# A change to a kernel

A Trainium2 kernel in raw Bass. Each change is traced through the code before it is run; then its result is given, and at the end why.

## The inputs

From the reference program:

~~~python
kernel_name = 'mk_perceiver_d2_seqx_r4_4dc64f'
~~~

The reference program's inputs, by name, type and shape:

~~~text
x: float32 [16, 64, 256]
ctx_1024: float32 [16, 1601, 256]
L0_xattn_Wq: float32 [256, 256]
L0_xattn_bq: float32 [256]
L0_xattn_Wk: float32 [256, 256]
L0_xattn_bk: float32 [256]
L0_xattn_Wv: float32 [256, 256]
L0_xattn_bv: float32 [256]
L0_attn_in_proj_w: float32 [1024, 256]
L0_attn_in_proj_b: float32 [1024]
L0_attn_conv_w: float32 [512, 1, 4]
L0_attn_conv_b: float32 [512]
L0_attn_x_proj_w: float32 [48, 512]
L0_attn_dt_proj_w: float32 [512, 16]
L0_attn_dt_proj_b: float32 [512]
L0_attn_A_log: float32 [512, 16]
L0_attn_D_param: float32 [512]
L0_attn_out_proj_w: float32 [256, 512]
L0_attn_out_proj_b: float32 [256]
L0_ffn_W_fc: float32 [1024, 256]
L0_ffn_W_proj: float32 [256, 1024]
L1_xattn_Wq: float32 [256, 256]
L1_xattn_bq: float32 [256]
L1_xattn_Wk: float32 [256, 256]
L1_xattn_bk: float32 [256]
L1_xattn_Wv: float32 [256, 256]
L1_xattn_bv: float32 [256]
L1_xattn_Wo: float32 [256, 256]
L1_xattn_bo: float32 [256]
L1_attn_Wq: float32 [256, 256]
L1_attn_bq: float32 [256]
L1_attn_Wk: float32 [256, 256]
L1_attn_bk: float32 [256]
L1_attn_Wv: float32 [256, 256]
L1_attn_bv: float32 [256]
L1_attn_Wo: float32 [256, 256]
L1_attn_bo: float32 [256]
L1_attn_Wtq: float32 [2, 256]
L1_attn_btq: float32 [2]
L1_attn_Wfq: float32 [256, 2]
L1_attn_bfq: float32 [256]
L1_ffn_gate_w: float32 [256, 8]
L1_ffn_gate_b: float32 [8]
L1_ffn_w1: float32 [8, 256, 256]
L1_ffn_b1: float32 [8, 256]
L1_ffn_w2: float32 [8, 256, 256]
L1_ffn_b2: float32 [8, 256]
~~~

## The kernel

This version passes the check below. Parts that the changes do not touch are left out, as marked.

~~~python
from contextlib import ExitStack
import numpy as np
import concourse.bass as bass
from concourse import mybir
F32 = mybir.dt.float32
F32R = mybir.dt.float32r
BF16 = mybir.dt.bfloat16
U32 = mybir.dt.uint32
ALU = mybir.AluOpType
ACT = mybir.ActivationFunctionType
AX = mybir.AxisListType
P = 128
B, L, D = 16, 64, 256
LK = 1601
TOK = B * L
TILES = TOK // P
KD = D // P
HALF = 512
EPS = 1e-5
NEG = -3.0e38
# ... lines 21 to 23 left out
SC_W = [min(HALF, LK - c * HALF) for c in range(4)]
DI, DS, DTR, KC = 512, 16, 16, 4
CH = DI // P
FF = 1024
FM = FF // P
H, DH = 16, 16
HG = P // DH
DV = DH + 1
E, TOPK = 8, 2
COLS = {}
# ... lines 34 to 36 left out
    COLS[_name] = (_n, _w)
    _n += _w
NCOLS = _n
ROWV = {n: i for i, n in enumerate(("bv0", "outb", "bq4", "bk4", "bv4", "bo4", "bv5", "bo5", "bfq"))}
# ... lines 41 to 43 left out
def tools(nc, ctx):
    def sb(name, shape, dt=F32):
        return ctx.enter_context(nc.sbuf_tensor(name, shape, dt))
    def ps(name, shape=(P, HALF), dt=F32):
        return ctx.enter_context(nc.psum_tensor(name, list(shape), dt))
    def sem(name):
        return ctx.enter_context(nc.semaphore(name))
    return sb, ps, sem
def col(k, name, i=0):
    a, _ = COLS[name]
    return k.cols[:, a + i:a + i + 1]
def rowvec(k, name):
    return k.rows[:, ROWV[name], :]
# ... lines 57 to 65 stand in the diff
def load_rest(e, k, i, r):
    for rows in (slice(0, 64), slice(64, REST)):
# ... lines 68 to 73 stand in the diff
    for kt in parts:
        i = e.matmul(dst, k.w_in[:, kt, at:at + P], k.xT[:, kt, h * HALF:(h + 1) * HALF], start=kt == 0, stop=kt == 1)
    return i
def xb(k, n):
    if n % 4 >= 2:
# ... lines 79 to 85 stand in the diff
        spare = k.xn[:, :, :].rearrange("p t d -> p (t d)")
        wqT = spare[:, 0:KD * (D + 1)].rearrange("p (c n) -> p c n", c=KD)
        qcol = spare[:, 3 * D:3 * D + KD]
        qconst = spare[:, 3 * D + KD:3 * D + KD + 1]
        qraw = spare[:, 4 * D:4 * D + TILES]
        wqk = k.wq0
        qkT = sb("qkT", [P, KD, TOK])
        qbk = sb("qbk", [P, TILES])
        cT, cN, cR, s_dT, s_dN = k.cT, k.cN, k.cR, k.s_dT, k.s_dN
        prob = [sb(f"prob{r}", [P, LK]) for r in range(2)]
# ... lines 96 to 103 left out
        S = ps("S", [P, 4 * HALF])
        tps = [ps(f"ptp{i}") for i in range(2)]
# ... lines 106 to 117 stand in the diff
        s_ex = sem("a_ex")
        s_tp = sem("a_tp")
# ... lines 120 to 122 left out
        s_on = sem("a_on")
        s_ot = sem("a_ot")
# ... lines 125 to 131 stand in the diff
        rstd = sb("a_rstd", [P, TILES])
        s_n0 = sem("a_n0")
        s_r0 = sem("a_r0")
        s_x0 = sem("a_x0")
        s_t0 = sem("a_t0")
        s_e0 = sem("a_e0")
# ... lines 138 to 143 left out
        s_in = sem("a_in")
        s_xb = sem("a_xb")
# ... lines 146 to 158 stand in the diff
            for i in range(2, TILES + 1):
                if i < TILES:
                    e.wait_ge(s_sc, i - 1)
                    load_columns(e, k, i, i % 2)
                if i >= 3:
                    e.wait_ge(s_pv, i - 2)
                load_rows(e, k, i - 1, (i - 1) % 2)
                load_rest(e, k, i - 1, (i - 1) % 2)
# ... lines 167 to 213 stand in the diff
                    e.wait_ge(s_te, 4 * i + g - 1)
                for c in groups[g]:
# ... lines 216 to 234 stand in the diff
                if g == 0:
                    e.wait_ge(s_on, i)
                if g == 3:
                    e.wait_ge(k.s_dR[r], 32 * (i // 2 + 1))
                for c in groups[g]:
                    for b in range(2):
                        v = cN[r][:, b, c, :] if c < ROWS else cR[r][:, b, :]
                        j = e.matmul(O[64 * b:64 * b + 64, 0:D], pT[0:n_keys(c), c, 64 * b:64 * b + 64], v,
                                     start=c == 0, stop=c == ROWS)
                return j
            def weighted(i):
# ... lines 246 to 248 left out
                for c in range(KD):
                    j = e.transpose(X[:, c * P:(c + 1) * P], on[:, c * P:(c + 1) * P], k.ident[:, :])
# ... lines 251 to 258 left out
            def turn_normed(n):
                dst = (bank[0], bank[1], tps[0], tps[1])[n]
                e.wait_ge(s_xn, 2 * n + 2)
                if n < 2:
                    e.wait_ge(s_ex, TILES)
                else:
                    e.wait_ge(s_te, 4 * TILES - 3 + n)
                for u in range(2):
                    for c in range(KD):
                        j = e.transpose(dst[:, (2 * u + c) * P:(2 * u + c + 1) * P],
                                        k.xn[:, 2 * n + u, c * P:(c + 1) * P], k.ident[:, :])
                j.then_inc(s_tn, 1)
            def begin_scan_layer(n, parts=range(KD)):
                if n == 0:
                    e.wait_ge(k.s_wi, 16)
                    e.wait_ge(s_xT, 2)
# ... lines 275 to 291 stand in the diff
                if i > TILES:
                    begin_scan_layer(0, [0])
# ... lines 294 to 297 left out
                if i < TILES:
                    scores(i)
# ... lines 300 to 304 left out
                if i <= TILES:
                    e.wait_ge(s_dN[(i - 1) % 2], 16 * ((i - 1) // 2 + 1))
                    for g in range(2):
                        values(i - 1, g)
                        turn(i - 1, g + 2)
                    values(i - 1, 2)
                    values(i - 1, 3).then_inc(s_pv, 1)
            begin_scan_layer(1)
            turn_normed(2)
# ... lines 314 to 336 stand in the diff
                e.wait_ge(s_mx, i + 1)
                e.activation(prob[i % 2][:, :], S[:, 0:LK], ACT.Exp, bias=nbias[:, :], scale=scale,
                             accum_out=total[i % 2][:, :]).then_inc(s_ex, 1)
            def root(g):
                ts = slice(NORMED[g][0], NORMED[g][-1] + 1)
                e.wait_ge(s_ln, 3 * g + 2)
                e.activation(sd[:, ts], veps[:, ts], ACT.Sqrt).then_inc(s_sd, 1)
            def move_normed(n):
                e.wait_ge(s_tn, n + 1)
# ... lines 346 to 370 stand in the diff
                    if i > 2:
                        e.wait_ge(s_wv, i - 2)
                    e.activation(onT[:, :, :], X[:, 0:D].rearrange("p (c n) -> p c n", c=KD), ACT.Copy
# ... lines 374 to 382 left out
            def keep_block(n):
                e.wait_ge(s_in, n + 1)
                e.wait_ge(s_tn, n + 1)
                e.activation(xb(k, n), bank[n + 2], ACT.Identity, bias=col(k, "inb", n)).then_inc(s_xb, 1)
            keep_block(0)
            root(2)
            keep_block(1)
            move_normed(2)
# ... lines 391 to 431 stand in the diff
                e.wait_ge(s_qr, 2 * half + 3)
                e.tensor_scalar(qbk[:, at], qraw[:, at], qconst, scale, ALU.add, ALU.mult).then_inc(s_q0, 1)
            def evacuate(i, g):
                e.wait_ge(s_tp, 4 * i + g + 1)
                if g == 0:
                    e.wait_ge(s_pv, i)
                n, c0 = len(groups[g]), groups[g][0]
                rows = n_keys(c0)
                e.tensor_copy(pT[0:rows, c0:c0 + n, :],
                              tps[g % 2][0:rows, 0:n * P].rearrange("p (c n) -> p c n", n=P)).then_inc(s_te, 1)
            def maximum(i):
                e.wait_ge(s_sc, i + 1)
                e.reduce_max(mx[:, :], S[:, 0:LK], AX.X).then_inc(s_m1, 1)
                e.wait_ge(s_m1, i * 2 + 1)
                e.wait_ge(s_q0, 1 + i // 4)
                e.tensor_scalar(full_max[:, :], mx[:, :], scale, qbk[:, i:i + 1], ALU.mult, ALU.add
                                ).then_inc(s_m1, 1)
                e.wait_ge(s_m1, i * 2 + 2)
                e.wait_ge(s_ex, i)
                e.tensor_scalar(nbias[:, :], full_max[:, :], -1.0, qbk[:, i:i + 1], ALU.mult, ALU.add
                                ).then_inc(s_mx, 1)
            def deviations(g):
                ts = slice(NORMED[g][0], NORMED[g][-1] + 1)
                e.wait_ge(s_st, NORMED[g][-1] + 1)
                for t in NORMED[g]:
                    j = e.bn_aggr(mv[:, t, :], k.stats[:, t, :])
                j.then_inc(s_ln, 1)
                e.wait_ge(s_ln, 3 * g + 1)
                e.tensor_scalar(veps[:, ts], mv[:, ts, 1], EPS, None, ALU.add).then_inc(s_ln, 1)
            def normalise(g):
                ts = slice(NORMED[g][0], NORMED[g][-1] + 1)
                e.wait_ge(s_sd, g + 1)
                e.reciprocal(rstd[:, ts], sd[:, ts]).then_inc(s_ln, 1)
                e.wait_ge(s_ln, 3 * g + 3)
# ... lines 466 to 479 stand in the diff
                    maximum(i)
                if i == TILES - 1:
                    deviations(0)
                if i >= 2:
                    e.wait_ge(s_wv, i - 1)
                    e.tensor_tensor(k.x[:, i - 2, :], k.x[:, i - 2, :], X[:, D:2 * D], ALU.add).then_inc(s_xa, 1)
                if i <= TILES:
                    for g in (2, 3):
                        evacuate(i - 1, g)
# ... lines 489 to 493 left out
                if i <= TILES:
# ... lines 495 to 499 left out
                    e.tensor_scalar(on[:, :], O[:, 0:D], rinv[:, :], None, ALU.mult).then_inc(s_on, 1)
# ... lines 501 to 511 left out
def load_states(e, m, g):
# ... lines 513 to 515 left out
    e.dma_start(m.bs[g % SLOTS][:, :, :].rearrange("p n t -> p (n t)"),
                rows.unsqueeze(0).to_broadcast([P, 2 * HALF])).then_inc(m.s_bs[g % SLOTS], 16)
def mamba(nc, k, m, loads):
    with ExitStack() as ctx:
        sb, ps, sem = tools(nc, ctx)
# ... lines 521 to 525 left out
        S = [k.xn[:, 4:8, :].rearrange("p t d -> p (t d)")] + [k.w_in[:, i, :] for i in range(2)]
# ... lines 527 to 529 left out
        T = ps("T", [P, 2 * HALF])
# ... lines 531 to 543 left out
        s_t0 = sem("m_t0")
# ... lines 545 to 562 left out
        s_e0 = sem("n_e0")
# ... lines 564 to 571 left out
        block = ctx.enter_context(nc.Block())
# ... lines 573 to 597 left out
        def _(e):
            loads(e)
            for h in range(2):
                if h == 0:
                    e.wait_ge(s_fa, ac_at["row", 0])
                else:
                    e.wait_ge(s_xe, 1)
                e.dma_start(m.b_dram[h], m.rows[B_AT:B_AT + DS, h * HALF:(h + 1) * HALF]).then_inc(s_bd, 16)
                e.wait_ge(s_bd, 16 * (h + 1))
                if h == 0:
                    for g in range(SLOTS):
                        load_states(e, m, g)
            for g in range(SLOTS, STEPS // 2):
                e.wait_ge(s_bu, 2 * (g - SLOTS) + 2)
                load_states(e, m, g)
        @block.gpsimd
        def _(e):
# ... lines 615 to 630 left out
            for s in range(STEPS):
# ... lines 632 to 638 left out
                if s % DS == 0:
                    e.wait_ge(s_dup, (4, 8, 10, 12)[s // DS])
# ... lines 641 to 645 left out
                e.tensor_tensor(dbu[s % NB][:, :, :], half(m.du, s // DS), row, ALU.mult).then_inc(s_bu, 1)
            e.wait_ge(k.s_rows, 16)
            e.tensor_tensor(k.x[:, :, :], k.x[:, :, :],
                            rowvec(k, "outb").unsqueeze(1).to_broadcast([P, TILES, D]), ALU.add).then_inc(s_xo, 1)
# ... lines 650 to 654 left out
        def _(e):
            by_batch = lambda a: a.rearrange("p (b l) -> p b l", l=L)[:, :, 1:L]
            def gate_part(n):
                c, h = n % CH, n // CH
                e.wait_ge(s_fp, pe_at["in", 8 + n])
                e.activation(m.sres[:, c, h * HALF:(h + 1) * HALF], zp[n % 4], ACT.Silu,
                             bias=col(k, "inb", CH + c)).then_inc(s_fa, 1)
            def keep_block(n):
# ... lines 663 to 665 left out
                e.activation(xb(k, n), zp[n % 4], ACT.Identity, bias=col(k, "inb", n % CH)).then_inc(s_fa, 1)
# ... lines 667 to 797 left out
        def _(e):
# ... lines 799 to 816 left out
            def positive(n):
                e.wait_ge(s_fp, pe_at["dt", n // CH])
                e.wait_ge(s_fa, ac_at["abs", n])
                dst = dq[n % 4] if n >= CH else m.du[:, n, 0:HALF]
# ... lines 821 to 874 left out
            def gate(u, j):
# ... lines 876 to 883 left out
                dst = k.gated[:, 2 * cp + j, :] if h else g
# ... lines 885 to 913 left out
        def _(e):
# ... lines 915 to 921 left out
            def turn(s, b):
                if b == 0:
                    e.wait_ge(s_h, s + 1)
                    e.wait_ge(s_e0, s)
                    if s == 0:
                        e.wait_ge(s_ct, 1)
                        e.wait_ge(s_vo, 2)
                else:
                    e.wait_ge(s_e1, s)
                    e.wait_ge(s_q, dve_before(s))
                for q in (2 * b, 2 * b + 1):
                    for j in range(2):
                        i = e.transpose(T[:, q * Q + j * P:q * Q + (j + 1) * P],
                                        S[s % NS][:, j * HALF + q * P:j * HALF + (q + 1) * P], k.ident[:, :])
                i.then_inc(s_t, 1)
# ... lines 937 to 956 left out
            def project(n):
                if n >= 6:
                    e.wait_ge(s_fa, ac_at[("xb", n - 4) if n < 12 else ("gate", n - 12)])
                project_in(e, k, n, zp[n % 4]).then_inc(s_fp, 1)
# ... lines 961 to 971 left out
            def dt_proj(h):
# ... lines 973 to 978 left out
                for c in range(CH):
                    at = slice(2 * DS * c, 2 * DS * c + DTR)
# ... lines 981 to 1068 left out
SPAN = 32
HC = H * SPAN // P
LEAD = 3
def ffn_and_heads(nc, k):
    beta, thr, spikes = 0.9, 1.0, 5
    scale = float(DH) ** -0.5
    with ExitStack() as ctx:
        sb, ps, sem = tools(nc, ctx)
# ... lines 1077 to 1090 left out
        s_fv = sem("f_dve")
# ... lines 1092 to 1101 left out
        warm = sb("hwarm", [P, 1])
# ... lines 1103 to 1108 left out
        mv = sb("hmv", [P, TILES, 2])
        veps = sb("hveps", [P, TILES])
        sd = sb("hsd", [P, TILES])
        rstd = sb("hrstd", [P, TILES])
        S = k.banks
        T = [ps(f"hT{i}") for i in range(2)]
        O = ps("hO")
        X = ps("hX")
# ... lines 1117 to 1125 left out
        s_sc = sem("h_sc")
        s_mx = sem("h_mx")
        s_sm = sem("h_sm")
        s_ex = sem("h_ex")
# ... lines 1130 to 1145 left out
        block = ctx.enter_context(nc.Block())
# ... lines 1147 to 1183 left out
        def _(e):
            for p in range(QUARTERS):
                e.wait_ge(s_fa, ac_at["v", p])
                if p >= 2:
                    e.wait_ge(k.s_vs[p % 2], 32)
                for b in range(2):
                    e.dma_start(k.vs[64 * b:64 * b + 64, 2 * p:2 * p + 2, :, :],
                                k.vx[64 * (1 - b):64 * (1 - b) + 64, 2 * p:2 * p + 2, :, :]).then_inc(k.s_vs[p % 2], 16)
# ... lines 1192 to 1277 left out
            def project(t):
                ac("x3", t // 2)
                if t >= 1:
                    e.wait_ge(s_b, t)
                else:
                    ve("cvec", 0)
                if t >= LEAD + 3:
                    e.wait_ge(s_xa, t - LEAD - 2)
                for c in range(KD):
                    j = e.matmul(X[:, D:2 * D], k.xT[:, c, t * P:(t + 1) * P], k.w4[0][:, c, :], start=c == 0, stop=c == 1)
                j.then_inc(s_pj, 1)
# ... lines 1289 to 1328 left out
            def turn(t, g):
                e.wait_ge(s_ex, t + 1)
                if 2 * t + g:
                    e.wait_ge(s_te, 2 * t + g)
                if g == 0:
                    ac(*(("v", 3), ("v", 3), ("x3", 3))[min(t, 2)])
                for u in range(4):
                    h = 2 * (4 * g + u)
                    j = e.transpose(T[0][:, u * P:(u + 1) * P], sm[t % 2][:, h:h + 2, :].rearrange("p h n -> p (h n)"),
                                    k.ident[:, :])
                j.then_inc(s_tp, 1)
# ... lines 1340 to 1864 left out
            def chain(ins, *name):
                done(ins, *name)
                own(*name)
# ... lines 1868 to 1986 left out
def phase_and_experts(nc, k, out):
    scale = 1.0 / float(D) ** 0.5
    n_pairs = float(L * L)
    with ExitStack() as ctx:
        sb, ps, sem = tools(nc, ctx)
# ... lines 1992 to 2009 left out
        warm = sb("warm", [P, 1])
        reT = k.reT
        mv = sb("mv5", [P, TILES, 2])
        veps = sb("veps5", [P, TILES])
        sd = sb("sd5", [P, TILES])
        rstd = sb("rstd5", [P, TILES])
# ... lines 2016 to 2036 left out
        s_pe = sem("p_pe")
# ... lines 2038 to 2062 left out
        block = ctx.enter_context(nc.Block())
# ... lines 2064 to 2082 left out
        half = lambda h: slice(HT * h, HT * (h + 1))
        @block.sync
        def _(e):
            for j in range(2 * E):
                n = j - SLOTS_W + 1
                if 0 < n <= ON_DVE:
                    e.wait_ge(s_lo, n)
                elif n > 0:
                    e.wait_ge(s_lp, n - ON_DVE)
                load_matrix(e, k, j)
            tiles = out.rearrange("b l d -> (b l) d").rearrange("(t p) d -> p t d", p=P)
            for h in range(2):
                for g in range(2):
                    e.wait_ge(s_a, 2 * E * (h + 1) + g + 1)
                    t = HT * h + 2 * g
                    e.dma_start(tiles[:, t:t + 2, :], k.x[:, t:t + 2, :]).then_inc(s_out, 16)
            e.wait_ge(s_out, 64)
        @block.tensor
        def _(e):
# ... lines 2102 to 2112 left out
            def project(m):
                for c in range(KD):
                    i = e.matmul(BK[QK[m]][:, :], k.w5[0][:, c, m * P:(m + 1) * P], k.xT[:, c, HALF:TOK], start=c == 0, stop=c == 1)
                done(i, "qk", m)
# ... lines 2117 to 2126 left out
            def scores(h):
                if h:
                    ac("v", 1, 1)
                for u, t in enumerate(tiles_of(h)):
                    for c in range(KD):
                        for b in range(2):
                            q = slice(t * P + 64 * b, t * P + 64 * b + 64)
                            i = e.matmul(BK[SC[h]][64 * b:64 * b + 64, u * L:(u + 1) * L], qT[:, c, q],
                                         k.xT[:, c, q],
                                         start=c == 0, stop=c == 1)
                done(i, "scores", h)
# ... lines 2138 to 2161 left out
            def turn(h):
                ac("exp", h)
                if h:
                    e.wait_ge(s_ct, 1)
                for u, t in enumerate(tiles_of(h)):
                    i = e.transpose(BK[PT[h]][:, u * P:(u + 1) * P], pb[:, t, :], k.ident[:, :])
                done(i, "pT", h)
# ... lines 2169 to 2196 left out
            def product(dst, hi, lo, w_hi, w_lo, first, last):
                for i, (a, b) in enumerate(((hi, w_hi), (hi, w_lo), (lo, w_hi))):
                    ins = e.matmul(dst, a, b, start=first and i == 0, stop=last and i == 2)
# ... lines 2200 to 2205 left out
            def hidden(n, blocks=range(KD)):
# ... lines 2207 to 2212 left out
                for m in blocks:
                    if n:
                        e.wait_ge(s_r, 2 * (n - 1) + m + 1)
                    cols = slice(m * P, (m + 1) * P)
# ... lines 2217 to 2319 left out
        def _(e):
# ... lines 2321 to 2326 left out
            def move(m):
                pe("qk", m)
                done(e.activation(qT[:, m, HALF:TOK], BK[QK[m]][:, :], ACT.Identity, bias=k.bq5[:, m:m + 1]), "qk", m)
# ... lines 2330 to 2352 left out
            def move_normed(h):
                for part in ("hi", "all"):
                    for g in range(2):
                        e.wait_ge(s_tp, 2 * h + g + 1)
                        t = HT * h + 2 * g
                        dst = (k.x_hi if part == "hi" else k.xT)[:, :, t * P:(t + 2) * P]
# ... lines 2359 to 2426 left out
        def _(e):
            for h in range(2):
                e.memset(pb[:, HT * h:HT * (h + 1), :], 0.0).then_inc(s_z, 1)
            for j in range(ON_DVE, 2 * E):
                e.wait_ge(s_hi, j + 1)
                e.tensor_tensor(k.w_lo[j // 2][:, j % 2, :, :], k.raw[j % SLOTS_W][:, :, :],
                                k.w_hi[j // 2][:, j % 2, :, :].bitcast(F32), ALU.subtract).then_inc(s_lp, 1)
        @block.vector
        def _(e):
# ... lines 2436 to 2439 left out
            def chain(ins, *name):
                done(ins, *name)
                e.wait_ge(s_ve, ve_at[name])
# ... lines 2443 to 2494 left out
                chain(e.tensor_scalar(o, o, -NEG, NEG, ALU.mult, ALU.add), "add")
# ... lines 2496 to 2500 left out
                chain(e.tensor_scalar(k.ok, k.ok, -NEG, NEG, ALU.mult, ALU.add), "add", 0)
# ... lines 2502 to 2513 left out
            def denominators(h):
                ac("exp", h)
                ts = half(h)
# ... lines 2517 to 2539 left out
            def normalise(h):
# ... lines 2541 to 2546 left out
                e.tensor_scalar(veps[:, hs], mv[:, hs, 1], EPS, None, ALU.add).then_inc(s_ln, 1)
                e.wait_ge(s_sd, h + 1)
                e.reciprocal(rstd[:, hs], sd[:, hs]).then_inc(s_ln, 1)
# ... lines 2550 to 2661 left out
def perceiver(nc, t, out):
    with ExitStack() as ctx:
        sb, ps, sem = tools(nc, ctx)
        k = Names()
        k.ctx, k.ctxT = t["ctx"], t["ctxT"]
        k.x = sb("x", [P, TILES, D])
        k.xn = sb("xn", [P, TILES, D])
        k.xT = sb("xT", [P, KD, TOK])
        k.ident = sb("ident", [P, P])
        k.cols = sb("cols", [P, NCOLS])
# ... lines 2672 to 2674 left out
        k.causal = sb("causal", [P, L])
        k.masked16 = sb("masked16", [P, L], BF16)
        k.ident16 = sb("ident16", [P, P], BF16)
        k.same_batch = sb("same_batch", [P, P])
        k.diag64 = sb("diag64", [P, L])
        k.iota8 = sb("iota8", [P, E])
# ... lines 2681 to 2683 left out
        k.wg = sb("wg", [P, KD, E])
        k.gateb = sb("gateb", [P, E])
        k.b2 = sb("b2", [E, D])
# ... lines 2687 to 2692 left out
        k.s_w2 = sem("s_w2")
        k.n_w2 = 16 * 7 + 1
        k.s_ws = sem("s_ws")
        k.s_wi = sem("s_wi")
# ... lines 2697 to 2703 stand in the diff
        k.xz = sb("xz", [P, 2, HALF])
        k.w_xp = sb("w_xp", [P, CH, P])
# ... lines 2706 to 2708 left out
        sb1, _, _ = tools(nc, ctx1)
        k.wq0, k.wk0T, k.wv0 = (sb1(n, [P, KD, D]) for n in ("wq0", "wk0T", "wv0"))
        k.cT = [sb1(f"cT{r}", [P, 2, KD, LK]) for r in range(2)]
# ... lines 2712 to 2715 left out
        k.s_dT = [sem(f"a_dT{r}") for r in range(2)]
        k.s_dN = [sem(f"a_dN{r}") for r in range(2)]
        def load_vectors(e, a, b, s):
            e.dma_start(k.rows[:, a:b, :].rearrange("p r d -> p (r d)"),
                        t["rows"][a:b].rearrange("r d -> (r d)").unsqueeze(0).to_broadcast([P, (b - a) * D])
                        ).then_inc(s, 16)
        def early_loads(e):
            e.dma_start(k.w_in[:, :, :], t["w_in"].rearrange("(c p) n -> p c n", p=P)).then_inc(k.s_wi, 16)
            e.dma_start(k.w_xp[:, :, 0:DTR + DS], t["w_xp"][:, 0:DTR + DS].rearrange("(c p) n -> p c n", p=P)
                        ).then_inc(k.s_w2, 16)
            e.dma_start(k.w_xp[:, :, C_AT:C_AT + DS], t["w_xp"][:, DTR + DS:DTR + 2 * DS].rearrange("(c p) n -> p c n", p=P)
                        ).then_inc(k.s_w2, 16)
            for c in range(CH):
                e.dma_start(k.w_dt[2 * DS * c:2 * DS * c + DTR, :], t["w_dt"][:, c * P:(c + 1) * P]).then_inc(k.s_w2, 16)
            e.dma_start(k.w_out[:, :, :], t["w_out"].rearrange("(c p) n -> p c n", p=P)).then_inc(k.s_w2, 16)
            load_vectors(e, 1, NROWS, k.s_rows)
            e.dma_start(k.trig[:, :, :], t["trig"]).then_inc(k.s_w4, 16)
            e.dma_start(k.wfq[1:3, :], t["wfq"]).then_inc(k.s_w5, 16)
            e.dma_start(k.wfq[3:5, :], t["rows"][ROWV["bo5"]:ROWV["bfq"] + 1]).then_inc(k.s_w5, 16)
            e.dma_start(k.btq[:, 0:2], t["btq"].unsqueeze(0).to_broadcast([P, 2])).then_inc(k.s_w5, 16)
# ... lines 2736 to 2788 stand in the diff
        k.w5v = sb4("w5v", [P, KD, D + 3])
        k.w5 = [k.w5v[:, :, 0:D] if i == 2 else sb4(f"w5{i}", [P, KD, D]) for i in range(4)]
# ... lines 2791 to 2800 left out
        k.ok = k.w_xp[:, :, 0:L]
        k.w4 = [sb3(f"w4{i}", [P, KD, D]) for i in range(4)]
        k.c0T = sb3("c0T", [P, KD, TOK])
        k.w_fc = sb3("w_fc", [P, KD, FF])
        k.w_pr = sb3("w_pr", [P, FM, D])
        def late_weights(e):
# ... lines 2807 to 2813 left out
            for c in range(KD):
                e.dma_start(k.c0T[:, c, :].rearrange("p (b n) -> p b n", n=L),
                            t["ctxT"][:, c * P:(c + 1) * P, 0:L].rearrange("b p n -> p b n")).then_inc(k.s_w4, 16)
# ... lines 2817 to 2820 left out
        _, ps, _ = tools(nc, pctx)
        k.banks = [ps(f"hS{i}", [P, 2 * HALF]) for i in range(2)]
        with ExitStack() as mctx:
            sb, _, _ = tools(nc, mctx)
# ... lines 2825 to 2833 left out
        with ExitStack() as wctx:
            sb, _, _ = tools(nc, wctx)
# ... lines 2836 to 2842 left out
        with ExitStack() as ectx:
            sb, _, _ = tools(nc, ectx)
# ... lines 2845 to 2852 left out
    half = DH // 2
# ... lines 2854 to 2858 left out
def layout(inputs):
    a = {n: np.asarray(v) for n, v in inputs.items()}
    T = np.transpose
    cols = [T(a["L0_xattn_bq"].reshape(2, P)), T(a["L0_xattn_bk"].reshape(2, P)),
# ... lines 2863 to 2897 left out
~~~

## The check

Each version is built for the chip and then run in the instruction-level simulator with its race detector on. The run must end, and the outputs must be finite and agree with the reference within bounds. A version can fail by a data race, a semaphore race, a deadlock, NaN or inf, wrong values, a read of memory that it has not written, or a refusal by the build. The simulator fills memory that was never written with NaN and refuses most reads of bytes that still belong to an earlier tile. The race detector takes semaphore waits and drains, with what follows from them, as order. Queue order serves between TensorE's matmuls and transposes, except in the row-tile case below; on another engine it does not order a compute instruction's write after an earlier compute instruction's read, whatever the distance. It also counts as data races, when nothing orders them, two engines on one PSUM bank and 32-partition quadrant, reads included; two matmuls from different row tiles of one tiling mode into one bank and quadrant; and two Pool instructions in which different Q7 cores both read or both write the same 16 partitions, the cores being counted from each operand's start partition. A wait on an engine's compute instruction covers its earlier compute instructions. Most reads of SBUF or PSUM bytes last written under another tensor's name are refused, padding included.

## Change 1, to the kernel above

~~~diff
--- before.py
+++ after.py
@@ -57,9 +57,9 @@
 def tile_stats(e, k, t):
     pick = (lambda a: a[:, t, :]) if isinstance(t, int) else (lambda a: a[:, bass.ds(t, 1), :].squeeze(1))
     return e.bn_stats(pick(k.stats), pick(k.x))
-def load_columns(e, k, i, r):
-    e.dma_start(k.cT[r][:, :, :, :], k.ctxT[2 * i:2 * i + 2].rearrange("b (c p) n -> p b c n", p=P)
-                ).then_inc(k.s_dT[r], 16)
+def load_columns(e, k, i, r, at=slice(0, LK), done=None):
+    e.dma_start(k.cT[r][:, :, :, at], k.ctxT[2 * i:2 * i + 2, :, at].rearrange("b (c p) n -> p b c n", p=P)
+                ).then_inc(done or k.s_dT[r], 16)
 def load_rows(e, k, i, r):
     e.dma_start(k.cN[r][:, :, :, :], k.ctx[2 * i:2 * i + 2, 0:MAIN, :].rearrange("b (p c) d -> p b c d", c=ROWS)
                 ).then_inc(k.s_dN[r], 16)
@@ -68,6 +68,8 @@
         e.dma_start(k.cR[r][rows, :, :], k.ctx[2 * i:2 * i + 2, MAIN + rows.start:MAIN + rows.stop, :].rearrange("b p d -> p b d")
                     ).then_inc(k.s_dR[r], 16)
 NORMED = (range(0, 4), range(4, 7), range(7, 8))
+FIRST = (range(0, 1), range(1, 4), range(4, TILES))
+GROUPS = (range(0, 1), range(1, 2), range(2, 4), range(4, 6), range(6, TILES))
 def project_in(e, k, n, dst, parts=range(KD)):
     c, h = n % CH, n // CH % 2
     at = (n // (2 * CH) * CH + c) * P
@@ -79,7 +81,7 @@
         return k.xz[:, n % 2, :]
     t = 4 * (n // 4) + 2 * (n % 2)
     return k.xn[:, t:t + 2, :].rearrange("p t d -> p (t d)")
-def cross_attention(nc, k, loads):
+def cross_attention(nc, k, first_loads, columns, constants, loads):
     scale = 1.0 / float(D) ** 0.5
     with ExitStack() as ctx:
         sb, ps, sem = tools(nc, ctx)
@@ -106,12 +108,13 @@
         O = ps("O")
         X = ps("X")
         s_pp = sem("a_pp")
-        s_pe = sem("a_pe")
         s_fold = sem("a_fold")
         s_fv = sem("a_fold_dve")
         s_fs = sem("a_fold_act")
         s_qr = sem("a_qr")
         s_q0 = sem("a_q0")
+        s_qa = sem("a_query_act")
+        s_qd = sem("a_query_dve")
         s_sc = sem("a_sc")
         s_m1 = sem("a_m1")
         s_mx = sem("a_mx")
@@ -125,7 +128,7 @@
         s_oe = sem("a_oe")
         s_wv = sem("a_wv")
         s_xa = sem("a_xa")
-        warm = sb("a_warm", [P, 1])
+        warm = sb("a_warm", [P, 2])
         mv = sb("a_mv", [P, TILES, 2])
         veps = sb("a_veps", [P, TILES])
         sd = sb("a_sd", [P, TILES])
@@ -146,13 +149,13 @@
         block = ctx.enter_context(nc.Block())
         bank = [S[:, i * HALF:(i + 1) * HALF] for i in range(4)]
         groups = [range(0, 4), range(4, 8), range(8, 12), range(12, 13)]
-        pblocks = [(m, h) for h in range(2) for m in range(KD)]
         def keys(c):
             return slice(c, c + (P - 1) * ROWS + 1, ROWS) if c < ROWS else slice(MAIN, LK)
         def n_keys(c):
             return P if c < ROWS else REST
         @block.sync
         def _(e):
+            first_loads(e)
             load_rows(e, k, 0, 0)
             load_rest(e, k, 0, 0)
             e.dma_start(k.wv0[:, :, :], k.w_v0.rearrange("(c p) n -> p c n", p=P)).then_inc(k.s_wv, 16)
@@ -167,47 +170,48 @@
             loads(e)
         @block.tensor
         def _(e):
-            e.wait_ge(k.s_const, k.n_ident)
-            def turn_first(half):
-                for t in range(4 * half, 4 * half + 4):
-                    e.wait_ge(s_x0, t + 1)
-                    for c in range(KD):
-                        i = e.transpose(bank[t // 2][:, (2 * (t % 2) + c) * P:(2 * (t % 2) + c + 1) * P],
-                                        prob[half][:, (t % 4) * D + c * P:(t % 4) * D + (c + 1) * P], k.ident[:, :])
-                    if t % 2:
-                        i.then_inc(s_t0, 1)
-            def fold():
+            def keep_busy(n):
+                for i in range(n):
+                    e.transpose(X[:, i % 4 * P:(i % 4 + 1) * P], k.ident[:, :], k.ident[:, :])
+            def turn_query_weights():
+                e.wait_ge(k.s_w0, k.n_w0)
                 for c in range(KD):
                     for r in range(KD):
                         i = e.transpose(O[:, c * D + r * P:c * D + (r + 1) * P], k.wq0[:, r, c * P:(c + 1) * P], k.ident[:, :])
                 i.then_inc(s_fold, 1)
+            def fold_query_bias():
                 for m in range(KD):
                     for c in range(KD):
                         i = e.matmul(tps[1][:, m:m + 1], k.wk0T[:, c, m * P:(m + 1) * P], col(k, "bq0", c),
                                      start=c == 0, stop=c == 1)
                 i.then_inc(s_fold, 1)
-                e.wait_ge(s_fv, 1)
+            def fold():
+                e.wait_ge(s_fs, 1)
                 for r in range(KD):
                     for c in range(KD):
                         i = e.matmul(tps[0][:, r * D:(r + 1) * D], wqT[:, c, r * P:(r + 1) * P], k.wk0T[:, c, :],
                                      start=c == 0, stop=c == 1)
                 i.then_inc(s_fold, 1)
+            def fold_key_bias():
+                e.wait_ge(s_fv, 1)
                 for c in range(KD):
                     i = e.matmul(X[:, 0:D + 1], col(k, "bk0", c).to_broadcast([P, P]), wqT[:, c, :], start=c == 0, stop=c == 1)
                 i.then_inc(s_fold, 1)
-            def project(half):
-                e.wait_ge(s_e0, 2 * half + 2)
-                if half == 0:
-                    e.wait_ge(s_fs, 2)
-                for n in (2 * half, 2 * half + 1):
-                    m, h = pblocks[n]
-                    if n == 1:
-                        turn_first(1)
-                    if n >= 2:
-                        e.wait_ge(s_pe, n - 1)
+            def turn_tokens(g, dst):
+                for u, t in enumerate(GROUPS[g]):
+                    e.wait_ge(s_x0, t + 1)
                     for c in range(KD):
-                        i = e.matmul(tps[n % 2][:, :], wqk[:, c, m * P:(m + 1) * P],
-                                     k.xT[:, c, h * HALF:(h + 1) * HALF], start=c == 0, stop=c == 1)
+                        i = e.transpose(dst[:, (2 * u + c) * P:(2 * u + c + 1) * P],
+                                        prob[t // 4][:, (t % 4) * D + c * P:(t % 4) * D + (c + 1) * P], k.ident[:, :])
+                i.then_inc(s_t0, 1)
+            def project(g, dst):
+                a, n = GROUPS[g][0] * P, len(GROUPS[g]) * P
+                e.wait_ge(s_e0, g + 1)
+                for m in range(KD):
+                    for c in range(KD):
+                        if g == 0 and m == 0 and c == 0:
+                            e.wait_ge(s_fs, 3)
+                        i = e.matmul(dst[m], wqk[:, c, m * P:(m + 1) * P], k.xT[:, c, a:a + n], start=c == 0, stop=c == 1)
                     i.then_inc(s_pp, 1)
             def turn(i, g):
                 if 4 * i + g >= 2:
@@ -216,19 +220,22 @@
                     j = e.transpose(tps[g % 2][0:n_keys(c), (c % 4) * P:(c % 4 + 1) * P], prob[i % 2][:, keys(c)],
                                     k.ident[:, :])
                 j.then_inc(s_tp, 1)
-            def scores(i):
+            def scores(i, chunks=range(4)):
                 r = i % 2
-                e.wait_ge(s_dT[r], 16 * (i // 2 + 1))
+                if i == 0 and chunks[0] == 0:
+                    e.wait_ge(k.s_d0, 16)
+                else:
+                    e.wait_ge(s_dT[r], 16 * (i // 2 + 1))
                 e.wait_ge(s_ex, i)
-                for c, w in enumerate(SC_W):
-                    if i == 0 and c >= 2:
-                        e.wait_ge(s_e0, c + 1)
+                for c in chunks:
+                    w = SC_W[c]
                     for kt in range(KD):
                         for b in range(2):
                             q = i * P + 64 * b
                             j = e.matmul(S[64 * b:64 * b + 64, c * HALF:c * HALF + w], qkT[:, kt, q:q + 64],
                                          cT[r][:, b, kt, c * HALF:c * HALF + w], start=kt == 0, stop=kt == 1)
-                j.then_inc(s_sc, 1)
+                if 3 in chunks:
+                    j.then_inc(s_sc, 1)
             def values(i, g):
                 r = i % 2
                 e.wait_ge(s_te, 4 * i + g + 1)
@@ -275,17 +282,40 @@
                 i = project_in(e, k, n, bank[n + 2], parts)
                 if KD - 1 in parts:
                     i.then_inc(s_in, 1)
-            turn_first(0)
-            e.wait_ge(k.s_w0, k.n_w0)
+            def pair(a, b, n):
+                return [a[:, 0:n], b[:, 0:n]]
+            def side(a, n):
+                return [a[:, 0:n], a[:, n:2 * n]]
+            e.wait_ge(k.s_const, 2)
+            keep_busy(22)
+            turn_query_weights()
+            fold_query_bias()
+            turn_tokens(0, bank[3])
             fold()
-            project(0)
-            e.wait_ge(s_pe, 2)
-            scores(0)
-            project(1)
-            e.wait_ge(s_q0, 2)
-            e.wait_ge(s_pe, 4)
+            project(0, pair(bank[0], bank[1], P))
+            fold_key_bias()
+            e.wait_ge(s_qa, 1)
+            e.wait_ge(s_qd, 1)
+            scores(0, range(0, 2))
+            turn_tokens(1, bank[3][:, D:2 * D])
+            turn_tokens(2, O)
+            e.wait_ge(s_e0, 2)
+            scores(0, range(2, 4))
+            project(1, side(tps[1], P))
+            project(2, side(tps[0], 2 * P))
+            turn_tokens(3, O)
+            e.wait_ge(s_qa, 3)
+            turn_tokens(4, tps[1])
+            e.wait_ge(s_ex, 1)
+            e.wait_ge(s_qd, 3)
+            turn(0, 0)
+            project(3, side(bank[0], 2 * P))
+            project(4, side(bank[1], 2 * P))
+            turn(0, 1)
+            e.wait_ge(s_qa, 5)
+            e.wait_ge(s_qd, 5)
             for i in range(1, TILES + 2):
-                if i <= TILES:
+                if 1 < i <= TILES:
                     e.wait_ge(s_ex, i)
                     for g in range(2):
                         turn(i - 1, g)
@@ -314,23 +344,27 @@
             turn_normed(3)
         @block.gpsimd
         def _(e):
+            constants(e)
             e.wait_ge(k.s_w2, k.n_w2)
             for c in range(1, CH):
                 i = e.tensor_copy(k.w_xp[:, :, 2 * DS * c:2 * DS * c + DTR], k.w_xp[:, :, 0:DTR])
             i.then_inc(k.s_ws, 1)
         @block.scalar
         def _(e):
-            def keep_fold():
+            def keep_turned():
+                e.wait_ge(s_fold, 1)
+                e.activation(wqT[:, :, 0:D], O[:, :].rearrange("p (c n) -> p c n", c=KD), ACT.Copy).then_inc(s_fs, 1)
+            def keep_bias():
                 e.wait_ge(s_fold, 2)
                 e.activation(qcol, tps[1][:, 0:KD], ACT.Copy).then_inc(s_fs, 1)
+            def keep_fold():
                 e.wait_ge(s_fold, 3)
                 e.activation(wqk[:, :, :], tps[0][:, :].rearrange("p (c n) -> p c n", c=KD), ACT.Copy).then_inc(s_fs, 1)
-            def move(n):
-                m, h = pblocks[n]
-                e.wait_ge(s_pp, n + 1)
-                e.wait_ge(s_fs, 1)
-                e.activation(qkT[:, m, h * HALF:(h + 1) * HALF], tps[n % 2][:, :], ACT.Identity, bias=qcol[:, m:m + 1]
-                             ).then_inc(s_pe, 1)
+            def move(g, m, src):
+                a, n = GROUPS[g][0] * P, len(GROUPS[g]) * P
+                e.wait_ge(s_pp, 2 * g + (m + 1 if g == 0 else KD))
+                e.wait_ge(s_fs, 2)
+                e.activation(qkT[:, m, a:a + n], src, ACT.Identity, bias=qcol[:, m:m + 1]).then_inc(s_qa, 1)
             def softmax(i):
                 if i >= 2:
                     e.wait_ge(s_tp, (i - 1) * 4)
@@ -346,25 +380,36 @@
                 src = (bank[0], bank[1], tps[0][:, :], tps[1][:, :])[n]
                 e.activation(k.xT[:, :, 2 * n * P:(2 * n + 2) * P].rearrange("p c (u n) -> p c u n", u=2),
                              src.rearrange("p (u c n) -> p c u n", u=2, c=KD), ACT.Copy).then_inc(s_xT, 1)
-            def root_first(half):
-                e.wait_ge(s_n0, 4 * half + 3)
-                e.activation(sd[:, 4 * half:4 * half + 4], veps[:, 4 * half:4 * half + 4], ACT.Sqrt).then_inc(s_r0, 1)
-            def move_first(n):
-                e.wait_ge(s_t0, n + 1)
-                e.activation(k.xT[:, :, 2 * n * P:(2 * n + 2) * P].rearrange("p c (u n) -> p c u n", u=2),
-                             bank[n].rearrange("p (u c n) -> p c u n", u=2, c=KD), ACT.Copy).then_inc(s_e0, 1)
+            def root_first(f):
+                ts = slice(FIRST[f][0], FIRST[f][-1] + 1)
+                e.wait_ge(s_n0, 4 * f + 3)
+                e.activation(sd[:, ts], veps[:, ts], ACT.Sqrt).then_inc(s_r0, 1)
+            def move_first(g, src):
+                a, u = GROUPS[g][0] * P, len(GROUPS[g])
+                e.wait_ge(s_t0, g + 1)
+                e.activation(k.xT[:, :, a:a + u * P].rearrange("p c (u n) -> p c u n", u=u),
+                             src.rearrange("p (u c n) -> p c u n", u=u, c=KD), ACT.Copy).then_inc(s_e0, 1)
+            columns(e)
+            e.wait_ge(k.s_const, 2)
+            e.activation(warm[:, 0:1], k.ident[:, 0:1], ACT.Sqrt)
             root_first(0)
-            move_first(0)
-            move_first(1)
+            keep_turned()
+            keep_bias()
+            move_first(0, bank[3][:, 0:D])
             keep_fold()
+            move(0, 0, bank[0][:, 0:P])
             root_first(1)
-            move(0)
-            move_first(2)
-            move_first(3)
-            move(1)
-            e.activation(warm[:, :], k.ident[:, 0:1], ACT.Exp)
-            move(2)
+            move_first(1, bank[3][:, D:2 * D])
+            move_first(2, O[:, :])
+            root_first(2)
+            e.activation(warm[:, 1:2], k.ident[:, 0:1], ACT.Exp)
+            move(1, 0, tps[1][:, 0:P])
+            move(1, 1, tps[1][:, P:2 * P])
             softmax(0)
+            move_first(3, O[:, :])
+            move_first(4, tps[1][:, :])
+            move(3, 0, bank[0][:, 0:2 * P])
+            move(3, 1, bank[0][:, 2 * P:4 * P])
             for i in range(1, TILES + 2):
                 if i >= 2:
                     e.wait_ge(s_ot, i - 1)
@@ -391,41 +436,49 @@
             move_normed(3)
         @block.vector
         def _(e):
-            for half in range(2):
-                ts = range(4 * half, 4 * half + 4)
+            def statistics(f):
+                ts = FIRST[f]
                 hs = slice(ts[0], ts[-1] + 1)
-                e.wait_ge(k.s_x[half], 16)
+                e.wait_ge(k.s_x[f], 16)
                 for t in ts:
                     j = tile_stats(e, k, t)
                 j.then_inc(s_n0, 1)
-                e.wait_ge(s_n0, 4 * half + 1)
+                e.wait_ge(s_n0, 4 * f + 1)
                 for t in ts:
                     j = e.bn_aggr(mv[:, t, :], k.stats[:, t, :])
                 j.then_inc(s_n0, 1)
-                e.wait_ge(s_n0, 4 * half + 2)
+                e.wait_ge(s_n0, 4 * f + 2)
                 e.tensor_scalar(veps[:, hs], mv[:, hs, 1], EPS, None, ALU.add).then_inc(s_n0, 1)
-                e.wait_ge(s_r0, half + 1)
+            def normalise_first(f):
+                ts = FIRST[f]
+                hs = slice(ts[0], ts[-1] + 1)
+                e.wait_ge(s_r0, f + 1)
                 e.reciprocal(rstd[:, hs], sd[:, hs]).then_inc(s_n0, 1)
-                e.wait_ge(s_n0, 4 * half + 4)
+                e.wait_ge(s_n0, 4 * f + 4)
                 for t in ts:
-                    e.tensor_scalar(prob[half][:, (t % 4) * D:(t % 4 + 1) * D], k.x[:, t, :], mv[:, t, 0:1], rstd[:, t:t + 1],
+                    e.tensor_scalar(prob[t // 4][:, (t % 4) * D:(t % 4 + 1) * D], k.x[:, t, :], mv[:, t, 0:1], rstd[:, t:t + 1],
                                     ALU.subtract, ALU.mult).then_inc(s_x0, 1)
-                if half == 0:
-                    e.wait_ge(k.s_w0, k.n_w0)
-                    e.tensor_copy(wqT[:, :, D], k.cols[:, COLS["bq0"][0]:COLS["bq0"][0] + KD])
-                    e.wait_ge(s_fold, 1)
-                    e.tensor_copy(wqT[:, :, 0:D], O[:, :].rearrange("p (c n) -> p c n", c=KD)).then_inc(s_fv, 1)
-            e.wait_ge(k.s_bv, 16)
-            e.wait_ge(s_x0, TILES)
-            e.tensor_tensor(k.x[:, :, :], k.x[:, :, :],
-                            rowvec(k, "bv0").unsqueeze(1).to_broadcast([P, TILES, D]), ALU.add)
+            def move(g, m, src):
+                a, n = GROUPS[g][0] * P, len(GROUPS[g]) * P
+                e.wait_ge(s_pp, 2 * g + (m + 1 if g == 0 else KD))
+                e.wait_ge(s_fs, 2)
+                e.tensor_scalar(qkT[:, m, a:a + n], src, qcol[:, m:m + 1], None, ALU.add).then_inc(s_qd, 1)
+            def value_bias():
+                e.wait_ge(k.s_bv, 16)
+                e.wait_ge(s_x0, TILES)
+                e.tensor_tensor(k.x[:, :, :], k.x[:, :, :],
+                                rowvec(k, "bv0").unsqueeze(1).to_broadcast([P, TILES, D]), ALU.add)
+            def late_constants():
+                e.wait_ge(k.s_const, k.n_const)
+                e.tensor_scalar(k.masked16[:, :], k.causal[:, :], -NEG, NEG, ALU.mult, ALU.add)
+                e.tensor_copy(k.ident16[:, :], k.ident[:, :])
             def key_bias(half):
                 at = slice(4 * half, 4 * half + 4)
                 xs = prob[half][:, 0:4 * D].rearrange("p (t d) -> p t d", d=D)
                 if half == 0:
                     e.wait_ge(s_fold, 4)
                     e.tensor_copy(qconst, X[:, D:D + 1]).then_inc(s_qr, 1)
-                e.wait_ge(s_t0, 2 * half + 2)
+                e.wait_ge(s_t0, (3, 5)[half])
                 e.tensor_tensor(xs, xs, X[:, 0:D].unsqueeze(1).to_broadcast([P, 4, D]), ALU.mult).then_inc(s_qr, 1)
                 e.wait_ge(s_qr, 2 * half + 2)
                 e.reduce_sum(qraw[:, at], xs, AX.X).then_inc(s_qr, 1)
@@ -466,14 +519,28 @@
                 for t in NORMED[g]:
                     e.tensor_scalar(k.xn[:, t, :], k.x[:, t, :], mv[:, t, 0:1], rstd[:, t:t + 1],
                                     ALU.subtract, ALU.mult).then_inc(s_xn, 1)
+            statistics(0)
+            normalise_first(0)
+            e.wait_ge(k.s_w0, k.n_w0)
+            e.tensor_copy(wqT[:, :, D], k.cols[:, COLS["bq0"][0]:COLS["bq0"][0] + KD]).then_inc(s_fv, 1)
+            move(0, 1, bank[1][:, 0:P])
+            statistics(1)
+            normalise_first(1)
             key_bias(0)
+            statistics(2)
+            maximum(0)
+            normalise_first(2)
+            move(2, 0, tps[0][:, 0:2 * P])
+            move(2, 1, tps[0][:, 2 * P:4 * P])
+            late_constants()
+            evacuate(0, 0)
+            move(4, 0, bank[1][:, 0:2 * P])
+            move(4, 1, bank[1][:, 2 * P:4 * P])
+            evacuate(0, 1)
+            value_bias()
             key_bias(1)
-            maximum(0)
-            e.wait_ge(s_pp, 4)
-            e.wait_ge(s_pe, 3)
-            e.tensor_scalar(qkT[:, 1, HALF:TOK], tps[1][:, :], qcol[:, 1:2], None, ALU.add).then_inc(s_pe, 1)
             for i in range(1, TILES + 2):
-                if i <= TILES:
+                if 1 < i <= TILES:
                     for g in range(2):
                         evacuate(i - 1, g)
                 if i < TILES:
@@ -2697,7 +2764,8 @@
         k.s_out = sem("s_out")
         k.s_bv = sem("s_bv")
         k.s_rows, k.s_const, k.s_w0, k.s_wv = (sem(n) for n in ("s_rows", "s_const", "s_w0", "s_wv"))
-        k.s_x = [sem(f"s_x{i}") for i in range(2)]
+        k.s_x = [sem(f"s_x{i}") for i in range(len(FIRST))]
+        k.s_d0 = sem("s_d0")
         k.n_ident = k.n_const = 5 + 3 + 3 + E
         k.n_w0 = 48
         k.w_in = sb("w_in", [P, KD, 2 * DI])
@@ -2736,53 +2804,49 @@
             e.dma_start(k.wg[:, :, :], t["wg"].rearrange("(c p) n -> p c n", p=P)).then_inc(k.s_w6, 16)
             e.dma_start(k.gateb[:, :], t["gateb"].unsqueeze(0).to_broadcast([P, E])).then_inc(k.s_w6, 16)
             e.dma_start(k.b2[:, :], t["b2"]).then_inc(k.s_w6, 16)
-        with nc.Block() as block:
-            @block.sync
-            def _(e):
-                tiles = t["x"].rearrange("b l d -> (b l) d").rearrange("(t p) d -> p t d", p=P)
-                e.dma_start(k.x[:, 0:4, :], tiles[:, 0:4, :]).then_inc(k.s_x[0], 16)
-                for n, w in (("wq0", k.wq0), ("wk0T", k.wk0T)):
-                    e.dma_start(w[:, :, :], t[n].rearrange("(c p) n -> p c n", p=P)).then_inc(k.s_w0, 16)
-                e.dma_start(k.x[:, 4:8, :], tiles[:, 4:8, :]).then_inc(k.s_x[1], 16)
-                load_columns(e, k, 0, 0)
-                load_vectors(e, 0, 1, k.s_bv)
-                load_columns(e, k, 1, 1)
-            @block.scalar
-            def _(e):
-                e.dma_start(k.cols[:, :], t["cols"]).then_inc(k.s_w0, 16)
-            @block.vector
-            def _(e):
-                e.wait_ge(k.s_const, k.n_const)
-                e.tensor_scalar(k.masked16[:, :], k.causal[:, :], -NEG, NEG, ALU.mult, ALU.add)
-                e.tensor_copy(k.ident16[:, :], k.ident[:, :])
-            @block.gpsimd
-            def _(e):
-                n = 0
-                def chain(ins):
-                    nonlocal n
-                    n += 1
-                    ins.then_inc(k.s_const, 1)
-                    e.wait_ge(k.s_const, n)
-                def keep(m, op, fill, base, pattern, mult):
-                    chain(e.affine_select(out=m, in_=m, compare_op=op, fill=fill, base=base,
-                                          pattern=pattern, channel_multiplier=mult))
-                for a in (80, 112):
-                    i = e.memset(k.w_xp[:, :, a:a + DS], 0.0)
-                i.then_inc(k.s_w2, 1)
-                chain(e.memset(k.ident[:, :], 0.0))
-                keep(k.ident[:, :], ALU.not_equal, 1.0, 0, [[-1, P]], 1)
-                chain(e.memset(k.causal[:, :], 1.0))
-                for b in range(2):
-                    keep(k.causal[64 * b:64 * b + 64, :], ALU.is_ge, 0.0, 0, [[-1, L]], 1)
-                chain(e.memset(k.diag64[:, :], 0.0))
-                for b in range(2):
-                    keep(k.diag64[64 * b:64 * b + 64, :], ALU.not_equal, 1.0, 0, [[-1, L]], 1)
-                chain(e.memset(k.same_batch[:, :], 0.0))
-                for b in range(2):
-                    chain(e.memset(k.same_batch[64 * b:64 * b + 64, 64 * b:64 * b + 64], 1.0))
-                for i in range(E):
-                    chain(e.memset(k.iota8[:, i:i + 1], float(i)))
-        cross_attention(nc, k, early_loads)
+        def first_loads(e):
+            tiles = t["x"].rearrange("b l d -> (b l) d").rearrange("(t p) d -> p t d", p=P)
+            def load_tokens(f):
+                ts = slice(FIRST[f][0], FIRST[f][-1] + 1)
+                e.dma_start(k.x[:, ts, :], tiles[:, ts, :]).then_inc(k.s_x[f], 16)
+            load_tokens(0)
+            for n, w in (("wq0", k.wq0), ("wk0T", k.wk0T)):
+                e.dma_start(w[:, :, :], t[n].rearrange("(c p) n -> p c n", p=P)).then_inc(k.s_w0, 16)
+            load_columns(e, k, 0, 0, slice(0, 2 * HALF), k.s_d0)
+            load_tokens(1)
+            load_columns(e, k, 0, 0, slice(2 * HALF, LK))
+            load_tokens(2)
+            load_columns(e, k, 1, 1)
+            load_vectors(e, 0, 1, k.s_bv)
+        def columns(e):
+            e.dma_start(k.cols[:, :], t["cols"]).then_inc(k.s_w0, 16)
+        def constants(e):
+            n = 0
+            def chain(ins):
+                nonlocal n
+                n += 1
+                ins.then_inc(k.s_const, 1)
+                e.wait_ge(k.s_const, n)
+            def keep(m, op, fill, base, pattern, mult):
+                chain(e.affine_select(out=m, in_=m, compare_op=op, fill=fill, base=base,
+                                      pattern=pattern, channel_multiplier=mult))
+            chain(e.memset(k.ident[:, :], 0.0))
+            keep(k.ident[:, :], ALU.not_equal, 1.0, 0, [[-1, P]], 1)
+            for a in (80, 112):
+                i = e.memset(k.w_xp[:, :, a:a + DS], 0.0)
+            i.then_inc(k.s_w2, 1)
+            chain(e.memset(k.causal[:, :], 1.0))
+            for b in range(2):
+                keep(k.causal[64 * b:64 * b + 64, :], ALU.is_ge, 0.0, 0, [[-1, L]], 1)
+            chain(e.memset(k.diag64[:, :], 0.0))
+            for b in range(2):
+                keep(k.diag64[64 * b:64 * b + 64, :], ALU.not_equal, 1.0, 0, [[-1, L]], 1)
+            chain(e.memset(k.same_batch[:, :], 0.0))
+            for b in range(2):
+                chain(e.memset(k.same_batch[64 * b:64 * b + 64, 64 * b:64 * b + 64], 1.0))
+            for i in range(E):
+                chain(e.memset(k.iota8[:, i:i + 1], float(i)))
+        cross_attention(nc, k, first_loads, columns, constants, early_loads)
         ctx1.close()
         ctx4, ctx3 = (ctx.enter_context(ExitStack()) for _ in range(2))
         sb4, sb3 = (tools(nc, c)[0] for c in (ctx4, ctx3))
~~~

### Trace

1. The diff, in order.
 - `load_columns` gains `at` and `done`: part of cT[r], and another semaphore.
 - FIRST = tiles 0 / 1-3 / 4-7; GROUPS = 0 / 1 / 2-3 / 4-5 / 6-7.
 - s_pe goes, s_qa and s_qd come; `warm` has two columns.
 - sync runs `first_loads`, and Pool runs `constants` inside the attention block.
 - PE start-up is rewritten over X, O, tps[0..1] and S banks 0-3. `scores(0)` is split, and turn(0,0), turn(0,1) leave the loop.
 - ACT: keep_turned, keep_bias, keep_fold, move, move_first by group.
 - DVE: statistics and normalise_first by FIRST, moves, late_constants, evacuate(0,0..1) hoisted.
 - s_x becomes three, s_d0 is new, and the loading Block with its closing barrier is gone.

2. Loads. cT[0][:, :, :, 0:1024] posts s_d0 16; 1024:1601 posts s_dT[0] 16. `scores(0, range(0, 2))` waits `k.s_d0, 16` and reads columns 0:1024. Chunks 2 and 3 wait s_dT[0] ≥ 16 and read 1024:1601 (65 columns in the last). Tile 2 needs s_dT[0] = 32, posted by the load behind `e.wait_ge(s_sc, 1)`; s_sc is raised only with chunk 3, after all reads of cT[0]. The sliced access keeps (b c) mergeable on both sides: p, bc, n. s_w0 has wq0, wk0T and cols = 48 = n_w0, waited only at the total. Each s_x[f] gets one 16.

3. Does losing the barrier expose a constant? ident is complete after two chained Pool increments, and PE and ACT wait `k.s_const, 2`. The chain count is 2+3+3+3+8 = 19, equal to 5+3+3+E. Each increment is waited by Pool before the next, so no wait has rival increments. `late_constants` waits 19 before reading causal, and Pool waits on nobody until then. The w_xp memsets cover 80:96 and 112:128. DMA fills 0:32 and C_AT onward (C_AT's value is left out; Pool's copies fill 32, 64, 96 plus 16). The single s_w2 increment plus 7·16 gives n_w2, and Pool waits for that total. All Pool operands of unwaited neighbours start at partition 0.

4. PE up to project(0). `keep_busy(22)` writes X from ident and nobody reads X until fold_key_bias rewrites 0:257. O gets turned wq0 (s_fold 1), tps[1] gets the query bias (2), bank 3 gets tile 0 (s_t0 1). `fold` waits s_fs ≥ 1, keep_turned's write of wqT[:, :, 0:D], and writes tps[0] (s_fold 3). ACT then raises s_fs to 2 (qcol) and 3 (wqk over wq0, whose turning was before s_fold 3). project(0) waits s_e0 1 and s_fs 3, filling banks 0 and 1 (s_pp 1, 2). fold_key_bias reads column D of wqT too: it waits `s_fv, 1`, the DVE copy.

5. Bank sharing at move 0: ACT reads bank 0 after s_pp 1 while PE writes bank 1; DVE reads bank 1 after s_pp 2. Scores into banks 0-1 wait s_qa 1 and s_qd 1. Different banks throughout.

6. Middle of start-up. Tile 1 turns into bank 3's upper half, after s_e0 1 freed the lower. Tiles 2-3 go to O, freed by s_fs 1. Could scores chunk 3 meet ACT reading bank 3? `e.wait_ge(s_e0, 2)` stands first, covering move_first(1). project(1) uses tps[1] (keep_bias done by s_fs 2), s_pp 3, 4; ACT waits 2·1+2 = 4 so never reads the bank between its halves. project(2) waits s_e0 3 and uses tps[0], s_pp 5, 6; DVE waits 6. Tiles 4-5 overwrite O after that s_e0 3. Tiles 6-7 overwrite tps[1] after `s_qa, 3`.

7. End of start-up. turn(0,0) overwrites tps[0] after s_ex 1 and s_qd 3. project(3) overwrites bank 0 after s_ex 1; that exponent followed s_mx 1 and so DVE's maximum as well. project(4) takes bank 1 and s_e0 5. turn(0,1) writes tps[1], which move_first(4) finished reading at s_e0 5. s_pp reaches 10; ACT waits 8 for bank 0, DVE 10 for bank 1. PE waits s_qa 5 and s_qd 5 before scores(1). Later turn(0,2) waits s_te 1 and turn(0,3) waits s_te 2, both supplied by the hoisted evacuations.

8. prob is both token buffer and exponent output. prob[0]: PE reads end at s_t0 3, and key_bias(0) waits 3 before scaling in place; softmax(0) waits s_mx 1, behind key_bias(0) on DVE. prob[1]: key_bias(1) waits s_t0 5; softmax(1) waits s_mx 2, issued on DVE after key_bias(1), whose reduction is waited by s_qr 5. DVE's own read after write of prob is closed because s_t0 3 and 5 rest on s_x0 4 and 8.

9. DVE counts. s_n0 runs 1-3, 4, 5-7, 8, 9-11, 12; waits 4f+1, 4f+2, 4f+3 (ACT), 4f+4 match. s_qr: 1, 2, 3 then 4, 5, matching 2·half+2 and +3. maximum(0) needs s_q0 1, given by key_bias(0) before it. value_bias rewrites x behind s_x0 8, which covers the earlier reads. qcol is read by DVE after s_fs 2. The Trainium skill page on VectorE says queue position alone does not make a read after write safe; each dependent pair here has such a wait.

10. Is there a cycle? DVE move(0,1) needs project(0), which needs s_const 2, s_x0 1, s_w0, ACT's fold moves and its move_first(0). ACT root_first(1) needs s_n0 7, after that move. key_bias(0) needs s_fold 4 and s_t0 3; PE gets there with s_qa 1, s_qd 1, s_x0 4. ACT root_first(2) needs s_n0 11, after key_bias(0). PE reaches s_sc 1 with s_e0 2 and s_dT. maximum(0) follows, then normalise_first(2) on s_r0 3, already reachable. softmax(0) needs s_qa's own earlier moves (s_pp 4) and s_mx 1. Then s_x0 8 feeds tiles 4-7, move_first(3), (4), then projects 3 and 4. evacuate(0,0) needs s_tp 1, which needs s_qd 3, issued before it. move(4) needs s_pp 10, which needs s_e0 5 but no s_te. Every wait points backwards.

11. Later tenants. O: values(0) follows project(3)'s wait s_e0 4, so ACT's last read of O is over. X: key_bias(1) reads it late, and weighted's entry wait is left out; its transposes consume `on`, produced after key_bias(1) on DVE. The xn scratch (wqT, qcol) is overwritten by normalise(0), and qraw by normalise(1), on DVE after later maxima, which follow s_qa 5 through scores. Any left-out use of s_pe or of s_x cannot be judged.

12. Operands: tensor_scalar reads one PSUM input plus an SBUF pointer; ACT reads PSUM; Pool touches SBUF only; every matmul output stays in one bank (at most 512 columns). SBUF grows by one column, and semaphores by three.

13. Weighing: no fault found. The riskiest new access is chunk 3 of scores(0) into bank 3 beside ACT's move_first(1), closed by `e.wait_ge(s_e0, 2)`; next is turn(0,0) into tps[0], closed by `e.wait_ge(s_qd, 3)`. The forecast is that it passes, with remaining doubt in left-out lines.

Verdict before the run: it passes the check (chance of passing: 87 in 100).

### Result

The version passed the check.

## Why change 1 passed

A near version failed with a data race:

~~~text
PsumBankConflict: PSUM bank conflict (core 0): Activation READ(ptp1) and the earlier PE WRITE(ptp1) both use PSUM bank 5, partitions 0-31, and nothing orders them: the earlier instruction is PE instruction #68 and engine Activation is only synchronized with PE instructions through #66.
Prior Instruction I-207 :  PE Matmult out=[dt.float32@ptp1_set+128:[[512, 128], [1, 128]]] in=[dt.float32@xT_set+1152:[[2048, 128], [1, 128]], dt.float32@wq0_set+384:[[512, 128], [1, 128]]] start_tensor_calc=False stop_tensor_calc=True tile_size=(128, 128) tile_position=(0, 0)  update:S[a_pp]++1
[cut]
~~~

From that version to this one:

~~~diff
--- before.py
+++ after.py
@@ -363,5 +363,5 @@
             def move(g, m, src):
                 a, n = GROUPS[g][0] * P, len(GROUPS[g]) * P
-                e.wait_ge(s_pp, 2 * g + m + 1)
+                e.wait_ge(s_pp, 2 * g + (m + 1 if g == 0 else KD))
                 e.wait_ge(s_fs, 2)
                 e.activation(qkT[:, m, a:a + n], src, ACT.Identity, bias=qcol[:, m:m + 1]).then_inc(s_qa, 1)
@@ -461,5 +461,5 @@
             def move(g, m, src):
                 a, n = GROUPS[g][0] * P, len(GROUPS[g]) * P
-                e.wait_ge(s_pp, 2 * g + m + 1)
+                e.wait_ge(s_pp, 2 * g + (m + 1 if g == 0 else KD))
                 e.wait_ge(s_fs, 2)
                 e.tensor_scalar(qkT[:, m, a:a + n], src, qcol[:, m:m + 1], None, ALU.add).then_inc(s_qd, 1)
~~~

The easiest place to break was `project(1, side(tps[1], P))`. It puts both m blocks of a group in one PSUM bank, columns 0:128 and 128:256, and raises s_pp after each block. Group 0 uses `pair(bank[0], bank[1], P)`, two banks, so there a reader may start when its own block is done.

The line that keeps it right is `e.wait_ge(s_pp, 2 * g + (m + 1 if g == 0 else KD))`. For g = 1 both ACT moves wait 4, by which time PE has finished the bank.

The near version waited `2 * g + m + 1`, which is 3 for move(1, 0). The message shows the outcome: Activation READ(ptp1) is ordered only through PE #66, while #68 writes `ptp1_set+128` in bank 5 and updates a_pp. ACT was reading the lower half while PE could still write the upper half.

The rule is in the message and in the Trainium skill's PSUM page: two engines on one bank and quadrant must be ordered, disjoint columns included. Groups 2, 3 and 4 also use `side`; with the wait at 2·g + 2 they read after 6, 8 and 10. The message names only the ACT pair of group 1; a DVE conflict on group 2 or 4, or an ACT one on group 3, is not run.

On a chip. No chip run of this version is shown, and a pass in the simulator leaves that open.

The trace in hindsight. The forecast was right. Step 6 decided it: it quoted the sum 2·1+2 = 4 and said ACT "never reads the bank between its halves", which is the exact fault of the near version. Step 7 did the same for 8 and 10. Recounted and agreeing: 19 constant increments, s_n0 to 12, s_qr to 5, s_qa and s_qd to 5 each, three more semaphores. Step 11 rested on left-out lines for the entry wait of `weighted` and for any other use of s_pe, and step 3 on the unprinted value of C_AT. The pass settles those doubts for the simulator only.

To carry over. When a change packs two matmul outputs that had a bank each into one PSUM bank and quadrant, check that the first reader on another engine waits for the last write there, not only for the columns it reads, or that the later write waits for that reader.
